# A change to a kernel

A Trainium2 kernel in raw Bass for eight cores. Each change is traced through the code before it is run; then its result is given, and at the end why.

## The inputs

From the reference program:

~~~python
kernel_name = 'mk_seq_postln_d1_jaxref_r8_698a29'
_drawn_inputs = setup_inputs
def setup_inputs(seed: int=0):
    np.random.seed(seed)
    _w = jnp.asarray
    def _L0_attn_setup():
        import jax, jax.numpy as jnp
        import numpy as np
        B, L = (4, 256)
        D_MODEL, D_INNER, D_STATE, DT_RANK, D_CONV = (128, 256, 16, 64, 4)
        key = jax.random.key(seed)
        ks = jax.random.split(key, 10)
        s = lambda k, shape, sc: jax.random.normal(k, shape, dtype=jnp.float32) * sc
        return {'x': s(ks[0], (B, L, D_MODEL), 1.0), 'W_in': s(ks[1], (2 * D_INNER, D_MODEL), D_MODEL ** (-0.5)), 'conv_w': s(ks[2], (D_INNER, D_CONV), D_CONV ** (-0.5)), 'conv_b': s(ks[3], (D_INNER,), 0.02), 'A_log': jnp.log(jnp.arange(1, D_STATE + 1, dtype=jnp.float32)), 'D': jnp.ones((D_INNER,), dtype=jnp.float32), 'W_x': s(ks[4], (DT_RANK + 2 * D_STATE, D_INNER), D_INNER ** (-0.5)), 'W_dt': s(ks[5], (D_INNER, DT_RANK), DT_RANK ** (-0.5)), 'b_dt': s(ks[6], (D_INNER,), 0.02) - 4.0, 'W_out': s(ks[7], (D_MODEL, D_INNER), D_INNER ** (-0.5))}
    _L0_attn_in = _L0_attn_setup()
    def _L0_ffn_setup():
        import jax, jax.numpy as jnp
        import numpy as np
        E = 8
        K = 2
        D = 128
        P = 512
        key = jax.random.key(seed)
        ks = jax.random.split(key, 8)
        s = lambda fan_in: 1.0 / np.sqrt(fan_in)
        x = jax.random.normal(ks[0], (2, 256, D), dtype=jnp.float32)
        W1 = jax.random.normal(ks[1], (E, D, P), dtype=jnp.float32) * s(D)
        b1 = jax.random.normal(ks[2], (E, P), dtype=jnp.float32) * 0.01
        W2 = jax.random.normal(ks[3], (E, P, D), dtype=jnp.float32) * s(P)
        b2 = jax.random.normal(ks[4], (E, D), dtype=jnp.float32) * 0.01
        Wr = jax.random.normal(ks[5], (D, E), dtype=jnp.float32) * s(D)
        br = jax.random.normal(ks[6], (E,), dtype=jnp.float32) * 0.01
        return {'x': x, 'W1': W1, 'b1': b1, 'W2': W2, 'b2': b2, 'Wr': Wr, 'br': br}
    _L0_ffn_in = _L0_ffn_setup()
    _d = {'L0_attn_x': _L0_attn_in['x'], 'L0_attn_W_in': _L0_attn_in['W_in'], 'L0_attn_conv_w': _L0_attn_in['conv_w'], 'L0_attn_conv_b': _L0_attn_in['conv_b'], 'L0_attn_A_log': _L0_attn_in['A_log'], 'L0_attn_D': _L0_attn_in['D'], 'L0_attn_W_x': _L0_attn_in['W_x'], 'L0_attn_W_dt': _L0_attn_in['W_dt'], 'L0_attn_b_dt': _L0_attn_in['b_dt'], 'L0_attn_W_out': _L0_attn_in['W_out'], 'L0_ffn_W1': _L0_ffn_in['W1'], 'L0_ffn_b1': _L0_ffn_in['b1'], 'L0_ffn_W2': _L0_ffn_in['W2'], 'L0_ffn_b2': _L0_ffn_in['b2'], 'L0_ffn_Wr': _L0_ffn_in['Wr'], 'L0_ffn_br': _L0_ffn_in['br']}
    _x0 = _d['L0_attn_x']
    _d['L0_attn_x'] = jax.random.normal(jax.random.fold_in(jax.random.key(seed), 1), (4, 1024, 128), dtype=_x0.dtype)
    del _x0
    return _d
def setup_inputs(seed=0):
    import zlib
    import numpy as np
    out = dict(_drawn_inputs(seed))
    spreads = {'L0_attn_D': (1.0, 0.2)}
    factors = {'L0_attn_b_dt': 64.0,
     'L0_ffn_b1': 8.0,
     'L0_ffn_b2': 8.0,
     'L0_attn_W_x': 8.0,
     'L0_attn_W_dt': 8.0,
     'L0_attn_A_log': 8.0}
    for name, (base, spread) in spreads.items():
        noise = np.random.default_rng([zlib.crc32(name.encode()), seed]).standard_normal(out[name].shape)
        drawn = base * np.exp(spread * noise) if base else spread * noise
        out[name] = jnp.asarray(drawn.astype(out[name].dtype))
    for name, factor in factors.items():
        out[name] = (out[name] * factor).astype(out[name].dtype)
    return out
~~~

## The kernel

This version passes the check below. Parts that the changes do not touch are left out, as marked.

~~~python
from contextlib import ExitStack
import numpy as np
import concourse.bass as bass
# ... lines 4 to 19 stand in the diff
    DI = wdt_in.shape[1]
    DH = DI // P
    RK = wdt_in.shape[0] - 1
    NS = (P - RK) // 4
    NE, PF = 2 * w1_in.shape[0], w1_in.shape[3]
    NC = PF // P
    TILES = HALF // P
    CHUNKS = 2
    TC = HALF // CHUNKS
    NT = TC // P
    TAPS = 4
# ... lines 31 to 38 left out
    NP = NS // 2
    PAIRS = CHUNKS * NP
    EF_RING, ABAR_RING, RING = 5, 6, 2
    Q = P // 2
    DG = DI // Q
    PAIR = DG * TC
    EXPERTS_HELD = 4
    HIDDEN = EXPERTS_HELD * NC
# ... lines 47 to 51 left out
    def sb(name, shape, dt=F32, scope=ctx):
        return scope.enter_context(nc.sbuf_tensor(name, shape, dt))
    def ps(name, shape):
        return ctx.enter_context(nc.psum_tensor(name, shape, F32))
    def sem(name):
        return ctx.enter_context(nc.semaphore(name))
    with ctx:
        mats = sb("mats", [P, 2 * DH + 2, P])
        wx, wout, ident, later_t = mats[:, 0:DH], mats[:, DH:2 * DH], mats[:, 2 * DH], mats[:, 2 * DH + 1]
        ones = sb("ones", [P, P])
        select = sb("select", [P, 2 * NS, Q], F32R)
        fold, turn_pick, d_diag = sb("fold", [P, Q]), sb("turn_pick", [P, 2]), sb("d_diag", [P, DH, P])
        w_in = sb("w_in", [P, 2 * DI])
        wdt = sb("wdt", [RK + 1, DI])
        vec = sb("vec", [P, NV])
        conv_w = vec[:, at["conv_w"]].rearrange("p (h k) -> p h k", h=DH)
        conv_b, d_skip, b1, b2, wr, br, alog, flag = (
            vec[:, at[n]] for n in ("conv_b", "d", "b1", "b2", "wr", "br", "alog", "flag"))
        a_exp, a_neg = sb("a_exp", [P, NS + NP]), sb("a_neg", [P, NS + NP])
        wr_hi, wr_lo = sb("wr_hi", [P, NE], F32R), sb("wr_lo", [P, NE], F32R)
# ... lines 72 to 75 left out
        x_sb = sb("x_sb", [P, TOKENS])
        xs_m = sb("xs_m", [P, DH, HALF])
        gate = sb("gate", [P, DH, HALF])
        bc_parts = sb("bc_parts", [P, HALF], F32R)
        b_warm = sb("b_warm", [P, TILES, NS, 2])
        u_w = sb("u_w", [P, TILES, DI])
        dt_both, u_both = sb("dt_both", [P, DG, HALF]), sb("u_both", [P, DG, HALF])
        h = [sb(f"h{i}", [P, DG, TC]) for i in range(RING)]
        hc = [sb(f"hc{i}", [P, DG, TC]) for i in range(RING)]
# ... lines 85 to 101 left out
        w2 = sb("w2", [P, NE, NC, DM], scope=before_ctx)
        hidden = sb("hidden", [P, HIDDEN, TC], scope=before_ctx)
        ef_room = [sb(f"ef{i}", [P, PAIR], scope=before_ctx) for i in range(EF_RING)]
        abar = sb("abar", [P, ABAR_RING, PAIR], scope=before_ctx)
        before_ctx.close()
        w2_lo = sb("w2_lo", [P, NE, NC, DM], F32R)
        hidden_lo_ring = sb("hidden_lo", [P, HIDDEN, TC], F32R)
        w2_hi_room = [sb(f"w2_hi{i}", [P, PAIR], F32R) for i in range(EF_RING)]
# ... lines 110 to 127 stand in the diff
        dt_late = h[0][:].rearrange("p g t -> p (g t)")[:, 0:DI]
        warmup = ef_room[0][:]
        w2_hi = [w[:, 0:2 * PF].rearrange("p (e c d) -> p e c d", e=2, c=NC) for w in w2_hi_room[0:NE // 2]]
        hidden_hi = hidden_hi_room[:, 0:EXPERTS_HELD, 0:NC * TC].rearrange("p e (c t) -> p e c t", c=NC)
        hidden_of, hidden_lo = (ring[:].rearrange("p (e c) t -> p e c t", c=NC) for ring in (hidden, hidden_lo_ring))
# ... lines 133 to 142 stand in the diff
        ysum_bank = banks[6]
        wide = banks[4:6]
        y_of = [(banks[7], banks[1])[e % 2] for e in range(NE)] + [(banks[7], banks[1], banks[2], banks[3])[e % 4] for e in range(NE)]
        attn_bank = [(banks[7], banks[0])[c][:, 0:TC] for c in range(CHUNKS)]
        x1t_bank = [(banks[1], banks[2])[c][:, 0:TC] for c in range(CHUNKS)]
        score_bank = [(banks[7], banks[3])[c][:, 0:NT * NE] for c in range(CHUNKS)]
        route_bank = [(banks[1], banks[3])[c][0:NE, 0:TC] for c in range(CHUNKS)]
        sum_bank = [(banks[6], banks[0])[c][:, 0:TC] for c in range(CHUNKS)]
        route_dram = nc.dram_tensor("route_scratch", (CHUNKS, NE, TC), F32, kind="Internal").ap()
        w_xr_loaded, w_z_loaded = sem("w_xr_loaded"), sem("w_z_loaded")
# ... lines 153 to 160 stand in the diff
        xr_ready, conv_begun, conv_step, tail_step = sem("xr_ready"), sem("conv_begun"), sem("conv_step"), sem("tail_step")
        xs_ready, z_ready, gate_ready = sem("xs_ready"), sem("z_ready"), sem("gate_ready")
# ... lines 163 to 174 stand in the diff
        h0_copied, b_warm_cleared = sem("h0_copied"), sem("b_warm_cleared")
        ef_read = sem("ef_read")
        gated, attn_ready = sem("gated"), sem("attn_ready")
        ln1_step, ln1_pow, ln1_done = sem("ln1_step"), sem("ln1_pow"), sem("ln1_done")
        ln2_step, ln2_pow, ln2_done = sem("ln2_step"), sem("ln2_pow"), sem("ln2_done")
        x1t_ready, x1t_hi_done, x1t_lo_done = sem("x1t_ready"), sem("x1t_hi_done"), sem("x1t_lo_done")
        score_ready, router_step, router_exp, route_turned, route_copied = (
            sem("score_ready"), sem("router_step"), sem("router_exp"), sem("route_turned"), sem("route_copied"))
        route_stored = sem("route_stored")
        weight_loaded = [sem(f"weight_loaded{i}") for i in range(4)]
# ... lines 185 to 198 left out
        def hidden_room_free(engine, e, j):
            if e >= EXPERTS_HELD:
                engine.wait_ge(y_ready, NE + e - EXPERTS_HELD + 1)
            elif (e, j) == (0, 0):
# ... lines 203 to 207 left out
                engine.wait_ge(hidden_hi_dve, HI_ON_DVE.index((e, j)) + 1)
        def tokens(c):
# ... lines 210 to 217 stand in the diff
        @block.sync
        def _(sp):
            sp.dma_start(w_in[:, 0:DI], w_in_in[0]).then_inc(w_xr_loaded, 16)
            sp.dma_start(x_sb[:, 0:HALF], xt[0]).then_inc(xw_loaded, 16)
            sp.dma_start(x_sb[:, HALF:TOKENS], xt[1]).then_inc(xm_loaded, 16)
            sp.dma_start(mats[:], mats_in).then_inc(mats_loaded, 16)
            sp.dma_start(w_in[:, DI:2 * DI], w_in_in[1]).then_inc(w_z_loaded, 16)
# ... lines 225 to 254 stand in the diff
                sp.dma_start(route_dram[c], route_rows[:]).then_inc(route_stored, 16)
                sp.wait_ge(route_stored, 16 * (c + 1))
                for k in range(4):
                    if c > 0:
                        sp.wait_ge(y_taken, NE * (c - 1) + 2 * k + 2)
                    sp.dma_start(weight[:, 2 * k:2 * k + 2, :],
                                 route_dram[c, 2 * k:2 * k + 2].partition_broadcast(P)).then_inc(weight_loaded[k], 16)
                if c > 0:
                    sp.wait_ge(ln2_done, c)
# ... lines 264 to 270 left out
        def _(pool):
# ... lines 272 to 276 left out
            pool.memset(b_warm[:], 0.0).then_inc(b_warm_cleared, 1)
            def over_partitions(rows):
                return rows.unsqueeze(2).to_broadcast([P, 2 * NS, Q])
            pool.wait_ge(mats_loaded, 16)
            pool.tensor_tensor(select[:], over_partitions(ident[:, RK:RK + 2 * NS]), over_partitions(ident[:, RK + 2 * NS:P]),
                               ALU.add).then_inc(select_set, 1)
            def rest_of_w1(k):
                two = slice(2 * k, 2 * k + 2)
# ... lines 285 to 307 stand in the diff
                pool.tensor_tensor(r[:], v[:], minus_half[:], ALU.pow).then_inc(done, 1)
            def route_exp(c):
                pool.wait_ge(router_step, ROUTER_STEPS * c + 3)
                pool.tensor_tensor(e_below[:], euler[:], below[:], ALU.pow).then_inc(router_exp, 1)
            def add_expert(c, e):
# ... lines 313 to 315 left out
                pool.tensor_tensor(total[c % 2][:], total[c % 2][:], weighted[e % 2][:], ALU.add).then_inc(ffn_added, 1)
# ... lines 317 to 351 left out
        def _(act):
            act.dma_start(vec[:], vec_in).then_inc(vec_loaded, 16)
            act.preload_act_table(ACT.Silu)
            def conv_begin(k):
# ... lines 356 to 358 left out
                act.activation(dst[:, i, :], xr_bank[k], ACT.Identity, bias=conv_b[:, i:i + 1],
                               scale=conv_w[:, i, TAPS - 1:TAPS]).then_inc(conv_begun, 1)
            def silu_x(k):
                dst = xs_w if k < DH else xs_m[:]
                act.wait_ge(conv_step, (TAPS - 1) * (k + 1))
                act.activation(dst[:, k % DH, :], dst[:, k % DH, :], ACT.Silu).then_inc(xs_ready, 1)
            def round_w1(k):
                act.wait_ge(w1_loaded[k], 16)
                act.copy(w1_hi[:, 2 * k:2 * k + 2], w1_raw[:, 2 * k:2 * k + 2]).then_inc(w1_hi_done, 1)
# ... lines 368 to 433 stand in the diff
                elif n >= ABAR_RING:
                    act.wait_ge(scan_done, n - ABAR_RING + 1)
                act.activation(abar_of[n], dt_both[:, :, tokens(c)], ACT.Exp,
                               scale=a_neg[:, NS + k:NS + k + 1]).then_inc(abar_ready, 1)
            def copy_h0_rows(k):
                act.wait_ge(ef_read, 2 * k + 2)
                if k > 1:
                    act.wait_ge(h0_turned, k - 1)
                act.copy(h0_rows[k % 2][:], h0_rows_bank[k % 2]).then_inc(h0_copied, 1)
            def carry_out(k):
                act.wait_ge(scan_done, k + 1)
                act.copy(carry[1][:, k, :], h[k % RING][:, :, TC - 1]).then_inc(carried, 1)
            def carry_in(k):
# ... lines 447 to 475 stand in the diff
                    round_w1({4: 1, 6: 2, 7: 3}[k])
            for n in range(NP + 1, PAIRS - 2):
                decay(n)
                if n == NP + 1:
                    carry_out(NP - 1)
            decay(PAIRS - 2)
            decay(PAIRS - 1)
# ... lines 483 to 497 left out
            def gelus(c):
                for pair in range(NE * NC // 2):
# ... lines 500 to 503 left out
                    G, E = NE * NC // 2 * c + pair, NE * c + 2 * pair // NC
# ... lines 505 to 524 left out
        def _(dve):
# ... lines 526 to 537 left out
            def conv_taps(k):
                dst = xs_w if k < DH else xs_m[:]
                i = k % DH
                done = (TAPS - 1) * k
                dve.wait_ge(conv_begun, k + 1)
                if k >= DH:
                    dve.wait_ge(tail_step, (TAPS - 1) * DH)
                for back in range(1, TAPS):
                    tap = conv_w[:, i, TAPS - 1 - back:TAPS - back]
                    if back > 1:
                        dve.wait_ge(conv_step, done)
                    ins = dve.scalar_tensor_tensor(out=dst[:, i, back:HALF], in0=xr_bank[k][:, 0:HALF - back], scalar=tap,
# ... lines 550 to 622 stand in the diff
                c, k = divmod(n, NP)
                dve.wait_ge(drive_done, n + 1)
                dve.wait_ge(abar_ready, n + 1)
                dve.wait_ge(*((carry_ready, k + 1) if c == 0 else (carried, k + 1)))
                if n >= RING:
                    dve.wait_ge(hc_done, n - RING + 1)
                    dve.wait_ge(carried, min(n - RING + 1, NP))
                for g in range(DG):
                    ins = dve.tensor_tensor_scan(h[n % RING][:, g], abar_of[n][:, g], drive[:, g],
                                                 carry[c][:, k, g:g + 1], ALU.mult, ALU.add)
                ins.then_inc(scan_done, 1)
# ... lines 634 to 710 left out
            def weigh(c, e):
                E = NE * c + e
# ... lines 713 to 738 left out
                statistics(c, attn_bank[c], stats, meanvar, vareps, ln1_step)
            def norm1_end(c):
# ... lines 741 to 746 stand in the diff
            gate_y(0)
            scan(8)
# ... lines 749 to 800 left out
        def _(pe):
# ... lines 802 to 806 left out
            for k in range(2 * DH):
                i, side = k % DH, k // DH
# ... lines 809 to 812 left out
            def gate_in(i):
                pe.matmul(z_bank[i], w_in[:, DI + i * P:DI + (i + 1) * P], x_sb[:, HALF:TOKENS], start=True,
                          stop=True).then_inc(z_ready, 1)
            def project_warm(i):
                pe.wait_ge(xs_ready, i + 1)
                return pe.matmul(xdbl_bank[0:RK, :], wx[:, i, 0:RK], xs_w[:, i, :], start=(i == 0), stop=(i == DH - 1))
# ... lines 819 to 836 stand in the diff
            for t in reversed(range(TILES)):
                ins = pe.matmul(vw_bank[:, t, :], dt_rank_w[:, t * P:(t + 1) * P], wdt[:], start=True, stop=True)
# ... lines 839 to 856 stand in the diff
            pe.matmul(later_bank[:, 2, :], later_t, dt_w[:, 2, :], start=False, stop=True).then_inc(later_ready, 1)
            pe.wait_ge(late_summed, 1)
            pe.matmul(later_bank[:, 0:2, :], ones[:], dt_late.unsqueeze(1).to_broadcast([P, 2, DI]), start=True, stop=False)
            pe.wait_ge(dt_w_ready, 2)
            pe.matmul(later_bank[:, 1, :], later_t, dt_w[:, 1, :], start=False, stop=False)
            pe.matmul(later_bank[:, 0, :], ones[:], dt_w[:, 1, :], start=False, stop=False)
# ... lines 863 to 869 stand in the diff
                for i in range(DH):
                    pe.matmul(ysum_bank[:, i * TC:(i + 1) * TC], d_diag[:, i, :], xs_m[:, i, tokens(c)], start=(i == 0),
                              stop=False)
            def sum_pair(n):
                pe.wait_ge(hc_done, n + 1)
                for g in range(DG):
                    i, q = divmod(g, 2)
                    ins = pe.matmul(ysum_bank[q * Q:(q + 1) * Q, i * TC:(i + 1) * TC], fold[:], hc[n % RING][:, g, :],
                                    start=False, stop=(n % NP == NP - 1 and i == DH - 1))
                ins.then_inc(hc_summed, 1)
            def spread(bank, row, n, ready):
                c = n // NP
                pe.matmul(bank, select[RK:P, row:row + 2].rearrange("p r q -> p (r q)"),
# ... lines 883 to 891 stand in the diff
            def rows_of_c(n):
                pe.wait_ge(drive_done, n + 1)
                if n > 0:
                    pe.wait_ge(hc_done, n)
                spread(c_rows, NS + 2 * (n % NP), n, c_ready)
# ... lines 897 to 900 left out
            def start_state(s):
# ... lines 902 to 904 left out
                if s == 0:
                    pe.wait_ge(warm_copied, 2)
# ... lines 907 to 913 stand in the diff
            def turn_states(k):
                if k == 0:
                    pe.wait_ge(picks_set, 2)
                pe.wait_ge(h0_copied, k + 1)
                for g in range(DG):
                    for j in range(2):
                        ins = pe.matmul(h0_turn_bank[k % 2][j * Q:(j + 1) * Q, g:g + 1], h0_rows[k % 2][:, g * Q:(g + 1) * Q],
                                        turn_pick[:, j:j + 1], start=True, stop=True)
                ins.then_inc(h0_turned, 1)
# ... lines 923 to 930 left out
            def out_projection(c):
                pe.wait_ge(gated, c + 1)
                for t in range(NT):
                    for i in range(DH):
                        ins = pe.matmul(attn_bank[c][:, t * P:(t + 1) * P], gated_y[:, i, t * P:(t + 1) * P], wout[:, i, :],
                                        start=False, stop=(t == NT - 1 and i == DH - 1))
                ins.then_inc(attn_ready, 1)
            def x1_turn(c):
                pe.wait_ge(ln1_done, c + 1)
                for t in range(NT):
                    ins = pe.transpose(x1t_bank[c][:, t * P:(t + 1) * P], x1[:, c * NT + t, :], ident)
# ... lines 942 to 948 left out
            def scores(c):
# ... lines 950 to 952 left out
                for t in range(NT):
                    w = slice(t * P, (t + 1) * P)
                    ins = split_product(score_bank[c][:, t * NE:(t + 1) * NE], x1t_hi[:, w], x1t_lo[:, w], wr_hi[:], wr_lo[:])
                ins.then_inc(score_ready, 1)
            def first_layer(c, e):
                for k in range(0, NC, 2):
                    G = (NE * NC * c + NC * e + k) // 2
                    if c == 0 and e % 2 == 0 and k == 0:
                        pe.wait_ge(w1_split, e // 2 + 1)
# ... lines 962 to 968 stand in the diff
                        w = slice((k + j) * P, (k + j + 1) * P)
                        ins = split_product(wide[G % 2][:, j * TC:(j + 1) * TC], w1_hi[:, e, w], w1_lo[:, e, w], x1t_hi[:],
                                            x1t_lo[:], rhs_lo_ready=(x1t_lo_done, c + 1) if e + k + j == 0 else None)
                    ins.then_inc(w1_ready, 1)
            def second_layer(c, e):
                E = NE * c + e
# ... lines 975 to 986 left out
                if c > 0:
                    pe.wait_ge(w2_split, e // 2 + 1)
                    for k in range(NC):
                        if k % 2 == 0:
                            half = e, k // 2
# ... lines 992 to 995 left out
                        i, hi, lo = e % (EXPERTS_HELD), w2_hi[e // 2][:, e % 2, k, :], w2_lo[:, e, k, :]
                        ins = split_product(y_of[E][:, 0:TC], hi, lo, hidden_hi[:, i, k], hidden_lo[:, i, k], k == 0, k == NC - 1)
# ... lines 998 to 1102 left out
    half = length // 2
# ... lines 1104 to 1120 left out
        np.eye(P, dtype=np.float32)[:, None], np.tri(P, k=-1, dtype=np.float32)[:, None]], axis=1)
    in_parts = lambda w, n: w.reshape(w.shape[0], n, -1).transpose(1, 0, 2)
    w1 = np.asarray(inputs["L0_ffn_W1"])
    w2 = np.asarray(inputs["L0_ffn_W2"])
# ... lines 1125 to 1133 left out
    for core in range(CORES):
# ... lines 1135 to 1151 left out
~~~

## The check

Each version is built for the chip and then run in the instruction-level simulator with its race detector on. The run must end, and the outputs must be finite and agree with the reference within bounds. A version can fail by a data race, a semaphore race, a deadlock, NaN or inf, wrong values, a read of memory that it has not written, or a refusal by the build. The simulator fills memory that was never written with NaN and refuses most reads of bytes that still belong to an earlier tile.

## Change 1, to the kernel above

~~~diff
--- before.py
+++ after.py
@@ -4,16 +4,12 @@
 from concourse import mybir
 F32 = mybir.dt.float32
 F32R = mybir.dt.float32r
-U8 = mybir.dt.uint8
 ALU = mybir.AluOpType
 ACT = mybir.ActivationFunctionType
 AX_X = mybir.AxisListType.X
 CORES = 8
 P = 128
 EPS = 1e-5
-LOG1P_SMALL = 2.0 ** -8
-EXP_CAP = 40.0
-EXP_LN = "natural_log_exp_and_others"
 def mamba_moe_half(nc, xt, w_in_in, mats_in, wdt_in, vec_in, w1_in, w2_in, out):
     DM, HALF = xt.shape[1:]
     TOKENS = 2 * HALF
@@ -110,18 +106,13 @@
         hidden_hi_room = sb("hidden_hi", [P, ABAR_RING, PAIR], F32R)
         ef = [e[:].rearrange("p (c d) -> p c d", c=TILES) for e in ef_room]
         w1_raw = hidden[:].rearrange("p a b -> p (a b)").rearrange("p (e f) -> p e f", e=NE)
-        w2_flat = w2[:].rearrange("p e c d -> p (e c d)")
         weight_flat = weight[:].rearrange("p e t -> p (e t)")
         WIDE = DH * HALF
         xs_w = weight_flat[:, 0:WIDE].rearrange("p (h t) -> p h t", h=DH)
         dt_w = weight_flat[:, WIDE:2 * WIDE].rearrange("p (c d) -> p c d", c=TILES)
-        dt_m, u_m = (w2_flat[:, i * WIDE:(i + 1) * WIDE].rearrange("p (h t) -> p h t", h=DH) for i in range(2))
-        abar_flat = abar[:].rearrange("p n r -> p (n r)")
-        e_w, l_w, p_w, e_m, l_m, p_m = (abar_flat[:, i * WIDE:(i + 1) * WIDE] for i in range(6))
         h_flat, hc_flat = (ring[1][:].rearrange("p g t -> p (g t)") for ring in (h, hc))
-        small_w, small_m = (h_flat[:, i * WIDE // 4:(i + 1) * WIDE // 4].bitcast(U8) for i in range(2))
+        dt_m = h_flat.rearrange("p (i t) -> p i t", i=DH)
         dt_rank_w, dt_rank_m = (hc_flat[0:RK + 1, i * HALF:(i + 1) * HALF] for i in range(2))
-        bc_low = hc[0][RK + 2 * NS:P].rearrange("p g t -> p (g t)")[:, 0:HALF]
         def by_group(flat):
             return flat.rearrange("p (g t) -> p g t", g=DG)
         abar_of = [by_group(abar[:, n % ABAR_RING]) for n in range(PAIRS - 1)] + [by_group(ef_room[-1][:])]
@@ -133,10 +124,10 @@
         A, B, C = ps("A", [P, 1024]), ps("B", [P, 1024]), ps("C", [P, 1024])
         bank6, bank7 = ps("bank6", [P, 512]), ps("bank7", [P, 512])
         banks = [A[:, 0:512], A[:, 512:1024], B[:, 0:512], B[:, 512:1024], C[:, 0:512], C[:, 512:1024], bank6[:], bank7[:]]
-        xr_bank, z_bank, xdbl_bank = banks[0:4], (banks[7], banks[4]), banks[6]
+        xr_bank, z_bank, xdbl_bank = banks[0:4], (banks[5], banks[4]), banks[6]
         bw_bank = banks[7][:, 0:TILES * NS].rearrange("p (c s) -> p c s", c=TILES)
-        vw_bank, vm_bank = A[:].rearrange("p (c d) -> p c d", c=TILES), banks[2:4]
-        xst_bank = later_bank = C[:].rearrange("p (c d) -> p c d", c=TILES)
+        xst_bank, vm_bank = A[:].rearrange("p (c d) -> p c d", c=TILES), [b.rearrange("p (i t) -> p i t", i=DH) for b in banks[2:4]]
+        vw_bank = later_bank = C[:].rearrange("p (c d) -> p c d", c=TILES)
         b_rows, c_rows, drive = banks[0][:, 0:TC], banks[0][:, TC:2 * TC], by_group(B[:])
         h0_turn_bank = [banks[i][:, DI:DI + DG] for i in (7, 1)]
         h0_rows_bank = [banks[i][:, 0:DI] for i in (7, 1)]
@@ -153,8 +144,8 @@
         xw_loaded, xm_loaded, vec_loaded = sem("xw_loaded"), sem("xm_loaded"), sem("vec_loaded")
         mats_loaded, wdt_loaded, w1_loaded = sem("mats_loaded"), sem("wdt_loaded"), [sem(f"w1_loaded{i}") for i in range(4)]
         w2_loaded = sem("w2_loaded")
-        dt_crossed, u_crossed, dt_own, u_own = sem("dt_crossed"), [sem(f"u_crossed{c}") for c in range(CHUNKS)], sem("dt_own"), sem("u_own")
-        dt_own_moved, u_own_moved = sem("dt_own_moved"), sem("u_own_moved")
+        dt_crossed, u_crossed = ([sem(f"{n}_crossed{c}") for c in range(CHUNKS)] for n in ("dt", "u"))
+        dt_own, u_own, dt_own_moved = sem("dt_own"), [sem(f"u_own{c}") for c in range(CHUNKS)], sem("dt_own_moved")
         warmup_set, dve_set, pool_set, wr_split, select_set, picks_set, d_diag_ready, h0_cleared = (
             sem("warmup_set"), sem("dve_set"), sem("pool_set"), sem("wr_split"), sem("select_set"), sem("picks_set"),
             sem("d_diag_ready"), sem("h0_cleared"))
@@ -163,12 +154,10 @@
         xdbl_w_ready, b_warm_ready, warm_copied = sem("xdbl_w_ready"), sem("b_warm_ready"), sem("warm_copied")
         xdbl_m_ready, main_copied, bc_ready = sem("xdbl_m_ready"), sem("main_copied"), sem("bc_ready")
         v_w_ready, v_m_ready, xst_ready = sem("v_w_ready"), sem("v_m_ready"), sem("xst_ready")
-        abs_done, exp_done, ln_done, soft_step = (
-            [sem(f"{n}_{side}") for side in ("w", "m")] for n in ("abs_done", "exp_done", "ln_done", "soft_step"))
-        xst_copied, late_summed = sem("xst_copied"), sem("late_summed")
-        dt_w_ready, dt_m_ready, u_w_ready, u_m_ready = sem("dt_w_ready"), sem("dt_m_ready"), sem("u_w_ready"), sem("u_m_ready")
+        late_summed, bc_rounded = sem("late_summed"), sem("bc_rounded")
+        dt_w_ready, dt_m_ready, u_w_ready = sem("dt_w_ready"), sem("dt_m_ready"), sem("u_w_ready")
         a_exp_ready, a_ready, later_ready = sem("a_exp_ready"), sem("a_ready"), sem("later_ready")
-        e_ready, f_pool, h0_turned = sem("e_ready"), sem("f_pool"), sem("h0_turned")
+        e_ready, f_dve, f_pool, h0_turned = sem("e_ready"), sem("f_dve"), sem("f_pool"), sem("h0_turned")
         carry_ready, carried = sem("carry_ready"), sem("carried")
         abar_ready, b_ready, c_ready = sem("abar_ready"), sem("b_ready"), sem("c_ready")
         drive_done, scan_done, hc_done, hc_summed = sem("drive_done"), sem("scan_done"), sem("hc_done"), sem("hc_summed")
@@ -210,8 +199,10 @@
             return slice(c * TC, (c + 1) * TC)
         def tiles(c):
             return slice(c * NT, (c + 1) * NT)
-        def columns(i):
-            return slice(i * WIDE // 2, (i + 1) * WIDE // 2)
+        LATE, EARLY = slice(TILES // 2, TILES), slice(0, TILES // 2)
+        BY_DVE = 2
+        def half_of_channels(j):
+            return slice(j * Q, (j + 1) * Q)
         def over_groups(rows):
             return rows.unsqueeze(1).to_broadcast([P, DG, TC])
         block = ctx.enter_context(nc.Block())
@@ -225,30 +216,23 @@
             sp.dma_start(wdt[:], wdt_in).then_inc(wdt_loaded, 16)
             for k in range(4):
                 sp.dma_start(w1_raw[:, 2 * k:2 * k + 2], w1_in[k]).then_inc(w1_loaded[k], 16)
-            def half_of_channels(j):
-                return slice(j * Q, (j + 1) * Q)
-            for k in range(DH):
-                i = DH - 1 - k
-                sp.wait_ge(dt_m_ready, k + 1)
+            def cross_dt(c):
+                sp.wait_ge(dt_m_ready, c + 1)
                 for j in range(2):
-                    sp.dma_start(dt_both[half_of_channels(j), 2 * i + 1 - j, :], dt_m[half_of_channels(1 - j), i, :]).then_inc(dt_crossed, 16)
-            for c in range(CHUNKS):
-                sp.wait_ge(u_m_ready, c + 1)
+                    sp.dma_start(dt_both[half_of_channels(1 - j), j::2, tokens(c)],
+                                 dt_m[half_of_channels(j), :, tokens(c)]).then_inc(dt_crossed[c], 16)
+            def cross_u(c):
                 for j in range(2):
-                    sp.dma_start(u_both[half_of_channels(j), 1 - j::2, tokens(c)],
-                                 u_m[half_of_channels(1 - j), :, tokens(c)]).then_inc(u_crossed[c], 16)
+                    sp.wait_ge(u_own[c], j + 1)
+                    sp.dma_start(u_both[half_of_channels(1 - j), j::2, tokens(c)],
+                                 u_both[half_of_channels(j), j::2, tokens(c)]).then_inc(u_crossed[c], 16)
+            cross_dt(0)
+            cross_u(0)
+            cross_dt(1)
             for j in range(2):
                 sp.dma_start(dt_both[half_of_channels(j), j::2, tokens(1)],
                              dt_m[half_of_channels(j), :, tokens(1)]).then_inc(dt_own_moved, 16)
-                sp.dma_start(u_both[half_of_channels(j), j::2, tokens(1)],
-                             u_m[half_of_channels(j), :, tokens(1)]).then_inc(u_own_moved, 16)
-            sp.wait_ge(dt_crossed, 16 * 2 * DH)
-            sp.wait_ge(dt_own, 2)
-            sp.wait_ge(u_own, 2)
-            for c in range(CHUNKS):
-                sp.wait_ge(u_crossed[c], 16 * 2)
-            sp.wait_ge(dt_own_moved, 16 * 2)
-            sp.wait_ge(u_own_moved, 16 * 2)
+            cross_u(1)
             sp.dma_start(w2[:], w2_in).then_inc(w2_loaded, 16)
             for c in range(CHUNKS):
                 sp.wait_ge(route_copied, c + 1)
@@ -285,23 +269,9 @@
                 pool.wait_ge(w1_hi_done, k + 1)
                 pool.tensor_tensor(w1_lo[:, two], w1_raw[:, two], w1_hi[:, two].bitcast(F32), ALU.subtract).then_inc(w1_split, 1)
             rest_of_w1(0)
-            pool.wait_ge(dt_w_ready, 1)
-            pool.tensor_tensor(dt_late, dt_w[:, TILES - 2], dt_w[:, TILES - 1], ALU.add).then_inc(late_summed, 1)
-            late, early = slice(TILES // 2, TILES), slice(0, TILES // 2)
-            for k, half in enumerate((late, early)):
-                pool.wait_ge(xst_copied, 1)
-                pool.wait_ge(dt_w_ready, k + 1)
-                pool.tensor_tensor(u_w[:, half], dt_w[:, half], u_w[:, half], ALU.mult).then_inc(u_w_ready, 1)
-            lo = bc_parts[RK + 2 * NS:P, :]
-            pool.wait_ge(main_copied, 3)
             pool.wait_ge(u_w_ready, 2)
-            pool.tensor_tensor(lo, bc_low, lo.bitcast(F32), ALU.subtract).then_inc(bc_ready, 1)
-            pool.wait_ge(bc_ready, 1)
-            for k, half in enumerate((late, early)):
-                pool.wait_ge(e_ready, k + 1)
-                pool.tensor_tensor(ef[0][:, half], ef[0][:, half], u_w[:, half], ALU.mult).then_inc(f_pool, 1)
-            for s in range(1, NS):
-                pool.wait_ge(e_ready, s + 2)
+            for s in range(BY_DVE, NS):
+                pool.wait_ge(e_ready, s + BY_DVE + 1)
                 pool.tensor_tensor(ef[s % EF_RING][:], ef[s % EF_RING][:], u_w[:], ALU.mult).then_inc(f_pool, 1)
             def power(step, value, done, v, r):
                 pool.wait_ge(step, value)
@@ -368,66 +338,46 @@
             def gate_z(i):
                 act.wait_ge(z_ready, i + 1)
                 act.activation(gate[:, i, :], z_bank[i], ACT.Silu).then_inc(gate_ready, 1)
-            def soft_exp_w(k):
-                w = columns(1 - k)
-                act.wait_ge(abs_done[0], k + 1)
-                act.activation(e_w[:, w], e_w[:, w], ACT.Softplus).then_inc(exp_done[0], 1)
-            def soft_ln_w(k):
-                w = columns(1 - k)
-                act.wait_ge(exp_done[0], k + 1)
-                act.activation(l_w[:, w], e_w[:, w], ACT.Ln, bias=1.0).then_inc(ln_done[0], 1)
+            def d_row(i):
+                act.wait_ge(mats_loaded, 16)
+                act.activation(d_diag[:, i, :], ident, ACT.Copy, scale=d_skip[:, i:i + 1]).then_inc(d_diag_ready, 1)
             act.wait_ge(vec_loaded, 16)
+            act.copy(wr_hi[:], wr).then_inc(wr_split, 1)
             conv_begin(0)
             conv_begin(1)
             conv_begin(2)
+            d_row(0)
             silu_x(0)
             conv_begin(3)
             gate_z(0)
+            d_row(1)
             silu_x(1)
             gate_z(1)
             act.wait_ge(xdbl_w_ready, 1)
             act.copy(dt_rank_w[0:RK, :], xdbl_bank[0:RK, :]).then_inc(warm_copied, 1)
             round_w1(0)
-            act.wait_ge(xst_ready, 1)
-            act.copy(u_w[:], xst_bank).then_inc(xst_copied, 1)
             silu_x(2)
-            act.copy(wr_hi[:], wr).then_inc(wr_split, 1)
             silu_x(3)
             act.preload_act_table(ACT.Softplus)
-            soft_exp_w(0)
-            soft_exp_w(1)
             act.wait_ge(xdbl_m_ready, 1)
             act.copy(dt_rank_m[0:RK, :], xdbl_bank[0:RK, :]).then_inc(main_copied, 1)
-            soft_ln_w(0)
-            soft_ln_w(1)
+            for k, half in enumerate((LATE, EARLY)):
+                act.wait_ge(v_w_ready, k + 1)
+                act.activation(dt_w[:, half], vw_bank[:, half], ACT.Softplus).then_inc(dt_w_ready, 1)
+            for c in range(CHUNKS):
+                act.wait_ge(v_m_ready, c + 1)
+                act.activation(dt_m[:, :, tokens(c)], vm_bank[c], ACT.Softplus).then_inc(dt_m_ready, 1)
+            act.preload_act_table(ACT.Exp)
             act.activation(a_exp[:], alog, ACT.Exp).then_inc(a_exp_ready, 1)
-            act.wait_ge(b_warm_ready, 1)
-            act.wait_ge(b_warm_cleared, 1)
-            for j in range(2):
-                ins = act.copy(b_warm[:, :, j::2, j], bw_bank[:, :, j::2])
-            ins.then_inc(warm_copied, 1)
-            for k in range(2):
-                act.wait_ge(v_m_ready, k + 1)
-                act.activation(e_m[:, columns(1 - k)], vm_bank[1 - k], ACT.Abs).then_inc(abs_done[1], 1)
-            for k in range(2):
-                w = columns(1 - k)
-                act.wait_ge(abs_done[1], k + 1)
-                act.wait_ge(dt_w_ready, k + 1)
-                act.activation(A[:, w], e_m[:, w], ACT.Exp, scale=-1.0).then_inc(exp_done[1], 1)
-                act.wait_ge(exp_done[1], k + 1)
-                act.activation(l_m[:, w], A[:, w], ACT.Ln, bias=1.0).then_inc(ln_done[1], 1)
-            act.copy(bc_parts[RK:P, :], xdbl_bank[RK:P, :]).then_inc(main_copied, 1)
-            act.copy(bc_low, xdbl_bank[RK + 2 * NS:P, :]).then_inc(main_copied, 1)
-            act.wait_ge(mats_loaded, 16)
-            for i in range(DH):
-                act.activation(d_diag[:, i, :], ident, ACT.Copy, scale=d_skip[:, i:i + 1]).then_inc(d_diag_ready, 1)
+            act.wait_ge(a_exp_ready, 1)
+            act.activation(a_neg[:], a_exp[:], ACT.Copy, scale=-1.0).then_inc(a_ready, 1)
             def decay_to_end(s):
                 if s >= EF_RING:
                     act.wait_ge(ef_read, s - EF_RING + 1)
                 act.activation(ef[s % EF_RING][:], later_bank, ACT.Exp, scale=a_neg[:, s:s + 1]).then_inc(e_ready, 1)
             def decay(n):
                 c, k = divmod(n, NP)
-                act.wait_ge(dt_crossed, 16 * 2 * DH)
+                act.wait_ge(dt_crossed[c], 16 * 2)
                 act.wait_ge(*((dt_own, 2) if c == 0 else (dt_own_moved, 16 * 2)))
                 if n == PAIRS - 1:
                     act.wait_ge(ef_read, NS)
@@ -447,29 +397,26 @@
                 act.wait_ge(h0_turned, k + 1)
                 act.activation(carry[0][:, k, :], h0_turn_bank[k % 2], ACT.Copy, scale=flag[:, 0:1]).then_inc(carry_ready, 1)
             act.wait_ge(a_ready, 1)
-            for k, half in enumerate((slice(TILES // 2, TILES), slice(0, TILES // 2))):
-                act.wait_ge(later_ready, k + 1)
-                act.activation(ef[0][:, half], later_bank[:, half], ACT.Exp, scale=a_neg[:, 0:1]).then_inc(e_ready, 1)
-            def copy_own(whole, both, ready, value, done):
-                act.wait_ge(ready, value)
-                for j in range(2):
-                    p = slice(j * Q, (j + 1) * Q)
-                    act.copy(both[p, j::2, tokens(0)], whole[p, :, tokens(0)]).then_inc(done, 1)
+            for s in range(BY_DVE):
+                for k, half in enumerate((LATE, EARLY)):
+                    act.wait_ge(later_ready, k + 1)
+                    act.activation(ef[s][:, half], later_bank[:, half], ACT.Exp, scale=a_neg[:, s:s + 1]).then_inc(e_ready, 1)
             AHEAD = 4
-            decay_to_end(1)
             decay_to_end(2)
-            copy_own(dt_m, dt_both, dt_m_ready, 2, dt_own)
-            copy_own(u_m, u_both, u_m_ready, 1, u_own)
-            decay_to_end(3)
-            decay(0)
             for k in range(NP):
                 copy_h0_rows(k)
-                if 2 * k + AHEAD < NS:
+                if k == 0:
+                    decay(0)
+                elif 2 * k + AHEAD < NS:
                     decay_to_end(2 * k + AHEAD)
                 carry_in(k)
+                if k == 0:
+                    decay_to_end(3)
                 decay(k + 1)
                 if k > 0:
                     carry_out(k - 1)
+                if k == 0:
+                    decay_to_end(AHEAD)
                 if 2 * k + AHEAD + 1 < NS:
                     decay_to_end(2 * k + AHEAD + 1)
                 if k in (4, 6, 7):
@@ -550,73 +497,60 @@
                                                    in1=dst[:, i, back:HALF], op0=ALU.mult, op1=ALU.add)
                     ins.then_inc(conv_step, 1)
                     done += 1
-            def soft_begin_w(k):
-                w = columns(1 - k)
-                dve.wait_ge(v_w_ready, k + 1)
-                dve.tensor_scalar(e_w[:, w], A[:, w], EXP_CAP, None, ALU.min).then_inc(abs_done[0], 1)
+            dve.wait_ge(wr_split, 1)
+            dve.tensor_tensor(wr_lo[:], wr, wr_hi[:].bitcast(F32), ALU.subtract).then_inc(wr_split, 1)
             conv_taps(0)
             conv_taps(1)
             conv_tails()
             conv_taps(2)
             conv_taps(3)
-            soft_begin_w(0)
             dve.wait_ge(mats_loaded, 16)
             dve.tensor_tensor(fold[:], ident[:, 0:Q], ident[:, Q:P], ALU.add).then_inc(picks_set, 1)
             dve.tensor_reduce(turn_pick[:], ident.rearrange("p (t r) -> p r t", t=TILES)[:, 0:2, :], AX_X, ALU.add).then_inc(picks_set, 1)
-            soft_begin_w(1)
-            dve.wait_ge(wr_split, 1)
-            dve.tensor_tensor(wr_lo[:], wr, wr_hi[:].bitcast(F32), ALU.subtract).then_inc(wr_split, 1)
-            def softplus(side, bank, e, log, poly, curve, small, dt, done):
-                def begin(k):
-                    w = columns(1 - k)
-                    dve.wait_ge(exp_done[side], k + 1)
-                    if side:
-                        dve.wait_ge(ln_done[side], k + 1)
-                    dve.tensor_scalar(poly[:, w], e[:, w], -0.5, 1.0, ALU.mult, ALU.add).then_inc(soft_step[side], 1)
-                    dve.tensor_scalar(small[:, w], e[:, w], LOG1P_SMALL, None, ALU.is_lt).then_inc(soft_step[side], 1)
-                def square(k, stepped):
-                    w = columns(1 - k)
-                    dve.wait_ge(soft_step[side], stepped)
-                    dve.tensor_tensor(curve[:, w], poly[:, w], e[:, w], ALU.mult).then_inc(soft_step[side], 1)
-                def mend(k, stepped):
-                    w = columns(1 - k)
-                    dve.wait_ge(soft_step[side], stepped)
-                    dve.wait_ge(ln_done[side], k + 1)
-                    dve.copy_predicated(log[:, w], small[:, w], curve[:, w]).then_inc(soft_step[side], 1)
-                def add(k, stepped):
-                    w = columns(1 - k)
-                    dve.wait_ge(soft_step[side], stepped)
-                    if side == 0:
-                        dve.tensor_tensor(dt[:, w], bank[:, w], log[:, w], ALU.max).then_inc(done, 1)
-                    else:
-                        dve.scalar_tensor_tensor(out=dt[:, w], in0=bank[:, w], scalar=0.0, in1=log[:, w], op0=ALU.max,
-                                                 op1=ALU.add).then_inc(done, 1)
-                begin(0)
-                square(0, 2)
-                begin(1)
-                mend(0, 3)
-                square(1, 5)
-                add(0, 6)
-                mend(1, 7)
-                add(1, 8)
-            dt_w_flat, dt_m_flat = weight_flat[:, WIDE:2 * WIDE], w2_flat[:, 0:WIDE]
-            softplus(0, A[:], e_w, l_w, p_w, p_w, small_w, dt_w_flat, dt_w_ready)
+            dve.wait_ge(b_warm_ready, 1)
+            dve.wait_ge(b_warm_cleared, 1)
+            for j in range(2):
+                ins = dve.tensor_copy(b_warm[:, :, j::2, j], bw_bank[:, :, j::2])
+            ins.then_inc(warm_copied, 1)
             dve.wait_ge(warm_copied, 2)
             dve.memset(h0_rows_bank[0], 0.0).then_inc(h0_cleared, 1)
-            dve.wait_ge(a_exp_ready, 1)
-            dve.tensor_scalar(a_neg[:], a_exp[:], -1.0, None, ALU.mult).then_inc(a_ready, 1)
-            softplus(1, B[:], A[:], l_m, p_m, A[:], small_m, dt_m_flat, dt_m_ready)
-            dve.wait_ge(dt_m_ready, 2)
-            dve.wait_ge(xs_ready, 2 * DH)
+            lo = slice(RK + 2 * NS, P)
+            dve.wait_ge(xdbl_m_ready, 1)
+            dve.tensor_copy(bc_parts[RK:P, :], xdbl_bank[RK:P, :]).then_inc(bc_rounded, 1)
+            dve.wait_ge(bc_rounded, 1)
+            dve.tensor_tensor(bc_parts[lo, :], xdbl_bank[lo, :], bc_parts[lo, :].bitcast(F32), ALU.subtract).then_inc(bc_ready, 1)
+            def u_of_warm(k, half):
+                dve.wait_ge(dt_w_ready, k + 1)
+                dve.tensor_tensor(u_w[:, half], xst_bank[:, half], dt_w[:, half], ALU.mult).then_inc(u_w_ready, 1)
+            def u_of_main(c):
+                dve.wait_ge(dt_m_ready, c + 1)
+                dve.wait_ge(xs_ready, 2 * DH)
+                for j in range(2):
+                    p = half_of_channels(j)
+                    dve.tensor_tensor(u_both[p, j::2, tokens(c)], dt_m[p, :, tokens(c)], xs_m[p, :, tokens(c)],
+                                      ALU.mult).then_inc(u_own[c], 1)
+            dve.wait_ge(dt_w_ready, 1)
+            dve.tensor_tensor(dt_late, dt_w[:, TILES - 2], dt_w[:, TILES - 1], ALU.add).then_inc(late_summed, 1)
+            dve.wait_ge(xst_ready, 1)
+            u_of_warm(0, LATE)
+            dve.wait_ge(u_w_ready, 1)
             dve.memset(h0_rows_bank[1], 0.0).then_inc(h0_cleared, 1)
-            for c in range(CHUNKS):
-                dve.tensor_tensor(u_m[:, :, tokens(c)], dt_m[:, :, tokens(c)], xs_m[:, :, tokens(c)], ALU.mult).then_inc(u_m_ready, 1)
+            u_of_main(0)
+            u_of_warm(1, EARLY)
+            for j in range(2):
+                p = half_of_channels(j)
+                dve.tensor_copy(dt_both[p, j::2, tokens(0)], dt_m[p, :, tokens(0)]).then_inc(dt_own, 1)
+            for s in range(BY_DVE):
+                for k, half in enumerate((LATE, EARLY)):
+                    dve.wait_ge(e_ready, 2 * s + k + 1)
+                    dve.wait_ge(u_w_ready, k + 1)
+                    dve.tensor_tensor(ef[s][:, half], ef[s][:, half], u_w[:, half], ALU.mult).then_inc(f_dve, 1)
             def drive_in(n):
                 c = n // NP
                 if n > 0:
                     dve.wait_ge(scan_done, n)
                 dve.wait_ge(u_crossed[c], 16 * 2)
-                dve.wait_ge(*((u_own, 2) if c == 0 else (u_own_moved, 16 * 2)))
+                dve.wait_ge(u_own[c], 2)
                 dve.wait_ge(b_ready, n + 1)
                 dve.tensor_tensor(drive, u_both[:, :, tokens(c)], over_groups(b_rows), ALU.mult).then_inc(drive_done, 1)
             def scan(n):
@@ -741,6 +675,8 @@
                 normalise(c, attn_bank[c], ln1_pow, meanvar, rstd, ln1_done)
             for n in range(NP):
                 drive_in(n)
+                if n == 0:
+                    u_of_main(1)
                 scan(n)
                 times_c(n)
             drive_in(8)
@@ -819,18 +755,24 @@
             def project_main(i):
                 pe.wait_ge(xs_ready, DH + i + 1)
                 return pe.matmul(xdbl_bank, wx[:, i, :], xs_m[:, i, :], start=(i == 0), stop=(i == DH - 1))
+            def b_of_warm(i):
+                for t in range(TILES):
+                    ins = pe.matmul(bw_bank[:, t, :], xs_w[:, i, t * P:(t + 1) * P], wx[:, i, RK:RK + NS],
+                                    start=(i == 0 and t == 0), stop=(i == DH - 1 and t == TILES - 1))
+                return ins
             pe.wait_ge(w_z_loaded, 16)
             gate_in(0)
+            gate_in(1)
             pe.wait_ge(mats_loaded, 16)
             project_warm(0)
-            gate_in(1)
+            b_of_warm(0)
             project_warm(1).then_inc(xdbl_w_ready, 1)
-            pe.wait_ge(gate_ready, DH)
+            pe.wait_ge(tail_step, (TAPS - 1) * DH)
             for t in range(TILES):
                 for i in range(DH):
                     ins = pe.transpose(xst_bank[:, t, i * P:(i + 1) * P], xs_w[:, i, t * P:(t + 1) * P], ident)
             ins.then_inc(xst_ready, 1)
-            pe.wait_ge(tail_step, (TAPS - 1) * DH)
+            pe.wait_ge(gate_ready, DH)
             pe.wait_ge(warm_copied, 1)
             pe.wait_ge(dve_set, 1)
             pe.wait_ge(wdt_loaded, 16)
@@ -839,18 +781,14 @@
                 if t % 2 == 0:
                     ins.then_inc(v_w_ready, 1)
             project_main(0)
-            pe.matmul(banks[7], ident, x_sb[:, 0:512], start=True, stop=True)
+            b_of_warm(1).then_inc(b_warm_ready, 1)
             project_main(1).then_inc(xdbl_m_ready, 1)
-            for t in range(TILES):
-                for i in range(DH):
-                    ins = pe.matmul(bw_bank[:, t, :], xs_w[:, i, t * P:(t + 1) * P], wx[:, i, RK:RK + NS], start=(i == 0),
-                                    stop=(i == DH - 1))
-            ins.then_inc(b_warm_ready, 1)
             pe.wait_ge(main_copied, 1)
             pe.wait_ge(conv_step, (TAPS - 1) * 2 * DH)
-            for i in reversed(range(DH)):
-                pe.matmul(vm_bank[i], wdt[:, i * P:(i + 1) * P], dt_rank_m[:], start=True, stop=True).then_inc(v_m_ready, 1)
-            pe.wait_ge(xst_copied, 1)
+            for c in range(CHUNKS):
+                for i in range(DH):
+                    ins = pe.matmul(vm_bank[c][:, i, :], wdt[:, i * P:(i + 1) * P], dt_rank_m[:, tokens(c)], start=True, stop=True)
+                ins.then_inc(v_m_ready, 1)
             pe.wait_ge(dt_w_ready, 1)
             pe.matmul(later_bank[:, 3, :], later_t, dt_w[:, 3, :], start=True, stop=True)
             pe.matmul(later_bank[:, 2, :], ones[:], dt_w[:, 3, :], start=True, stop=False)
@@ -863,7 +801,7 @@
             pe.matmul(later_bank[:, 0, :], later_t, dt_w[:, 0, :], start=False, stop=True).then_inc(later_ready, 1)
             def skip_in(c):
                 if c == 0:
-                    pe.wait_ge(main_copied, 3)
+                    pe.wait_ge(bc_ready, 1)
                     pe.wait_ge(d_diag_ready, DH)
                 else:
                     pe.wait_ge(gated, c)
@@ -883,9 +821,8 @@
                           bc_parts[RK:P, tokens(c)], start=True, stop=True).then_inc(ready, 1)
             def rows_of_b(n):
                 if n == 0:
-                    pe.wait_ge(bc_ready, 1)
                     pe.wait_ge(select_set, 1)
-                    pe.wait_ge(dt_m_ready, 2)
+                    pe.wait_ge(u_w_ready, 2)
                 else:
                     pe.wait_ge(drive_done, n)
                 spread(b_rows, 2 * (n % NP), n, b_ready)
@@ -907,7 +844,7 @@
                 if j == 0 and k < 2:
                     pe.wait_ge(h0_cleared, k + 1)
                 for t in reversed(range(TILES)):
-                    pe.wait_ge(f_pool, s + 2 if s > 0 else TILES // 2 - t // 2)
+                    pe.wait_ge(*((f_dve, 2 * s + TILES // 2 - t // 2) if s < BY_DVE else (f_pool, s - BY_DVE + 1)))
                     ins = pe.matmul(h0_rows_bank[k % 2][32 * t:32 * t + 2], b_warm[:, t, s, :],
                                     ef[s % EF_RING][:, t, :], start=(j == 0), stop=(j == 1))
                 ins.then_inc(ef_read, 1)
@@ -962,7 +899,7 @@
                     if e + k == 0:
                         pe.wait_ge(x1t_hi_done, c + 1)
                     if G == 0:
-                        pe.wait_ge(e_ready, NS + 1)
+                        pe.wait_ge(e_ready, NS + BY_DVE)
                     if G >= 2:
                         pe.wait_ge(gelu_done, G - 1)
                     for j in range(2):
~~~

### Trace

1. The diff, hunk by hunk.
- Header: constants for the hand-made softplus go.
- Buffers: `dt_m` moves from `w2` to `h[1]` (`h_flat`). `u_m`, the `e_/l_/p_` views, `small_*` and `bc_low` go.
- PSUM: `z_bank` becomes banks 5, 4. `xst_bank` becomes `A` (banks 0, 1), `vw_bank` becomes `C` (banks 4, 5) beside `later_bank`, and `vm_bank` is banks 2, 3 split by chunk.
- Semaphores: `dt_crossed` and `u_own` per chunk; `u_own_moved`, `xst_copied` and the `soft_*` family go; `bc_rounded` and `f_dve` are new.
- SP: crossings go per chunk, and the block of waits before the `w2` load goes.
- Pool: only products for `s >= BY_DVE` remain.
- ACT: one `Softplus` per half, d rows early, `a_neg` by ACT, a reordered decay start.
- DVE: b_warm copies, the bc split, `u_of_warm`, `u_of_main`, `dt_own` and the first ef products.
- PE: `b_of_warm` accumulates over i in bank 7; transposes move to `A`; vm goes by chunk; new waits in `rows_of_b` and `start_state`.

2. Shapes. The names give HALF 512, TILES 4, CHUNKS 2, TC 256, DI 256, DH 2, RK 64, NS 16. So `C[:].rearrange("p (c d) -> p c d", c=TILES)` puts tiles 0 and 1 in bank 4, and tiles 2 and 3 in bank 5. `LATE` is tiles 2:4, `EARLY` is 0:2.

3. `bw_bank` in bank 7. `start=(i == 0 and t == 0)` clears the bank's bits once. The other tiles of i=0 then overwrite, and i=1 adds. The Trainium skill's PSUM page gives this as a working idiom for disjoint columns of one bank. Bank 7 no longer holds z, and the filler matmul into `banks[7]` is deleted. This closes.

4. `warm_copied` now has increments from ACT and DVE. Can the wait for 1 on PE be met by DVE? DVE's copy waits `b_warm_ready`, which PE raises in `b_of_warm(1)`, after its own `pe.wait_ge(warm_copied, 1)`. The order is fixed, so no semaphore race.

5. `xst_bank` in `A`. The transposes wait for `tail_step` 6, after DVE's taps 0 and 1 and the tails. `u_of_warm(0, LATE)` reads bank 1, then `dve.wait_ge(u_w_ready, 1)` precedes the memset of `h0_rows_bank[1]`, also bank 1. EARLY reads bank 0, and `rows_of_b(0)` waits `u_w_ready` 2 before writing bank 0. This closes.

6. `drive` is all of `B`, while ACT reads bank 3 for chunk 1 of `dt_m`. `rows_of_b(0)` no longer waits `dt_m_ready` 2. Is ACT's read still ahead of `drive_in(0)`? DVE waits `e_ready` up to 4 in its ef products. ACT raises those after both `dt_m` activations, and the skill's PSUM page calls the ScalarE queue strict FIFO. This closes for bank 3.

7. `vw_bank` and `later_bank` are now the same memory. The writers and readers of bank 4 (tiles 0 and 1):
- PE writes v in `for t in reversed(range(TILES))`, raising `v_w_ready` to 1 after t=2 and to 2 after t=0.
- ACT reads `vw_bank[:, half]` in Softplus: LATE raises `dt_w_ready` to 1, EARLY to 2.
- PE then writes `later_bank[:, 3, :]` and `[:, 2, :]` after `pe.wait_ge(dt_w_ready, 1)`. That is bank 5, already read by ACT. Good.
- PE next runs `pe.wait_ge(late_summed, 1)`, then `pe.matmul(later_bank[:, 0:2, :], ones[:], dt_late..., start=True, stop=False)`. That writes all of bank 4.
- Only after it stands `pe.wait_ge(dt_w_ready, 2)`.
Does `late_summed` imply that ACT has read EARLY? DVE raises it after `dve.wait_ge(dt_w_ready, 1)` alone. Its earlier waits include `b_warm_ready`, `xdbl_m_ready`, `bc_rounded` and `warm_copied` 2; none comes from ACT's EARLY read. PE's own earlier waits include `main_copied` 1 (raised by ACT before both Softplus calls), `conv_step` 12 and `dt_w_ready` 1. None covers it either.
So ACT's EARLY read of bank 4 and PE's write to bank 4 are unordered. In the old code `vw_bank` was `A`, so the early write of `C` was harmless. This stays open as a data race. ACT starts EARLY right after LATE, and DVE's add of 256 columns follows that same LATE completion, so an overlap in time is plausible too; there the PSUM page describes a bank collision.

8. `dt_m` in `h[1]`. Who reads it last? SP's `cross_dt(1)` and the two `dt_own_moved` DMAs read `dt_m[..., tokens(1)]`. `scan(1)` writes `h[1 % RING]`, the same bytes. Its printed waits are `drive_done` 2, `abar_ready` 2 and `carry_ready` 2; `n >= RING` is false. `decay(1)` waits `dt_crossed[0]` and `dt_own`, and `drive_in(1)` waits `u_crossed[0]`, `u_own[0]` and `b_ready`. None names `dt_crossed[1]` or `dt_own_moved`. `u_of_main(1)` does not order the DMA reads either. The printed lines thus leave a second unordered pair, a DMA read against a DVE write, later than step 7.

9. Remaining counts. `e_ready` totals 2·2 + 14 = 18, which equals `NS + BY_DVE`. `f_dve` ends at 4: `start_state(1)` waits 2·1 + 2 − t//2, so at most 4. `f_pool` for s=15 is 14, with 14 trips. `cross_u(c)` waits `u_own[c]` 1 and 2, both raised. `copy_h0_rows(0)` needs `ef_read` 2, fed by ef 0 and 1 without ACT's later work. No cycle appears.

10. Operands. `u_of_warm` takes one PSUM and one SBUF input; the bc subtraction likewise, on partitions 96:128. `d_row` and the a_neg activation have SBUF operands. Nothing is illegal by the skill's rules.

11. Ranking. The unordered PE write of bank 4 against ACT's EARLY Softplus is met first and is missing an order on every schedule. The `h[1]` overwrite comes later and is the same kind. Wrong values could follow, but the race detector should speak first. The forecast is a data race.

Verdict before the run: it fails with a data race (chance of passing: 4 in 100).

### Result

The version failed with a data race.

~~~text
PsumBankConflict: PSUM bank conflict (core 0): PE WRITE(C) and the earlier Activation READ(C) both use PSUM bank 4, partitions 0-31, and nothing orders them: the earlier instruction is Activation instruction #19 and engine PE is only synchronized with Activation instructions through #18.
Prior Instruction I-247 : ACT Activation wait:S[v_w_ready]>=2 out=[dt.float32@weight_set+1024:[[2048, 128], [1, 512]]] in=[dt.float32@C_set:[[1024, 128], [1, 512]], 0, 1, 0] func=ActivationFunctionType.Softplus  update:S[dt_w_ready]++1
Current Instruction I-1250 :  PE Matmult wait:S[late_summed]>=1 out=[dt.float32@C_set:[[1024, 128], [1, 512]]] in=[dt.float32@h0_set:[[1024, 128], [0, 2], [1, 256]], dt.float32@ones_set:[[128, 128], [1, 128]]] start_tensor_calc=True stop_tensor_calc=False tile_size=(128, 128) tile_position=(0, 0) 
~~~

## Trying a fix

Step 7 found it: PE's `ones` matmul into `later_bank[:, 0:2, :]`, held by `late_summed` only, meets Activation #19, the EARLY `Softplus` read of bank 4. Its order must come from `dt_w_ready` 2, now waited one line too late. Step 8's `h[1]` pair, DMA reads of `dt_m` against `scan(1)`, needs `dt_crossed[1]` and `dt_own_moved` likewise.

~~~diff
--- before.py
+++ after.py
@@ -559,4 +559,7 @@
                 dve.wait_ge(abar_ready, n + 1)
                 dve.wait_ge(*((carry_ready, k + 1) if c == 0 else (carried, k + 1)))
+                if n == 1:
+                    dve.wait_ge(dt_crossed[1], 16 * 2)
+                    dve.wait_ge(dt_own_moved, 16 * 2)
                 if n >= RING:
                     dve.wait_ge(hc_done, n - RING + 1)
@@ -795,6 +798,6 @@
             pe.matmul(later_bank[:, 2, :], later_t, dt_w[:, 2, :], start=False, stop=True).then_inc(later_ready, 1)
             pe.wait_ge(late_summed, 1)
+            pe.wait_ge(dt_w_ready, 2)
             pe.matmul(later_bank[:, 0:2, :], ones[:], dt_late.unsqueeze(1).to_broadcast([P, 2, DI]), start=True, stop=False)
-            pe.wait_ge(dt_w_ready, 2)
             pe.matmul(later_bank[:, 1, :], later_t, dt_w[:, 1, :], start=False, stop=False)
             pe.matmul(later_bank[:, 0, :], ones[:], dt_w[:, 1, :], start=False, stop=False)
~~~

ACT raises `dt_w_ready` to 2 only after reading bank 4, and `v_w_ready` 2 precedes PE's wait, so no cycle arises. Both DMA counts reach 32: SP needs only `dt_m_ready` 2 and `u_own[0]` 2, all raised before `scan(0)`. The risk is a further unordered pair in left-out lines or a value fault from the new `Softplus` path, hidden so far by the first stop. Passing is the likelier outcome. Chance of passing: 82 in 100.

The patched version passed the check.

The run confirms that, with all three added or moved waits in place, the check finds no fault; the patched version was not run on a chip. The patch cures the fault: both reads now come before the writes over them. PE's `ones` matmul can no longer start before the EARLY `Softplus` ends. No run tested the `scan(1)` hunk alone, so its need rests on the printed lines; they show no further place to mend.

## Why change 1 failed

A wait guards a PSUM bank only if its count comes after the last read by the bank's old reader. A count raised after the LATE half says nothing of the EARLY half. Before the change `vw_bank` was `A` and `later_bank` was `C`, so the wait for `dt_w_ready` 2 only guarded the operands `dt_w[:, 1, :]` and `dt_w[:, 0, :]`.

A chip could be harmed too. The Trainium skill's PSUM page says that two engines on one bank and quadrant at once raise `PSUM_COLLISION` and that colliding reads return wrong data. PE could also overwrite v before ACT reads it. Whether they overlap in time on a chip was not run.

The trace in hindsight. Step 7 decided it and holds: the run stopped at the pair that it names. Step 9's counts, recounted, also hold: `e_ready` 4 + 14 = 18, `f_pool` 14, `f_dve` 4.

Step 8's pair, `scan(1)` writing `h[1]` while DMAs may still read `dt_m`, is not in the message. The printed lines give it no order without the waits for `dt_crossed[1]` and `dt_own_moved` that the patched version adds at `n == 1`. That makes it likely real; it was not run alone. The pass also bears out steps 3, 5 and 9 on bank 7, banks 0 and 1, and the counts, for the simulator only.

To carry over. When a change puts two PSUM views on one bank, check that the waits before the new writer cover the old reader's last read, not only the operands; a wait placed for an operand may stand one instruction too late.
